# A change to a kernel

A Trainium2 kernel in Tile. Each change is traced through the code before it is run; then its result is given, and at the end why.

## The inputs

From the reference program:

~~~python
kernel_name = 'mk_adj_preln_d4_adj_256_8db07b'
~~~

The reference program's inputs, by name, type and shape:

~~~text
x: float32 [128, 64, 256]
adj: float32 [64, 64]
L0_gnn_Wg0: float32 [256, 256]
L0_gnn_bg0: float32 [256]
L0_gnn_Wg1: float32 [256, 256]
L0_gnn_bg1: float32 [256]
L0_gnn_Wih: float32 [4, 1024, 256]
L0_gnn_Whh: float32 [4, 1024, 256]
L0_gnn_bih: float32 [4, 1024]
L0_gnn_bhh: float32 [4, 1024]
L1_gnn_W_lin: float32 [256, 256]
L1_gnn_W_val: float32 [256, 256]
L1_gnn_a: float32 [4, 64]
L1_gnn_W_out: float32 [256, 256]
L1_gnn_src: int32 [512]
L1_gnn_dst: int32 [512]
L2_gnn_W1: float32 [512, 256]
L2_gnn_b1: float32 [512]
L2_gnn_g1: float32 [512]
L2_gnn_be1: float32 [512]
L2_gnn_W2: float32 [256, 512]
L2_gnn_b2: float32 [256]
L2_gnn_g2: float32 [256]
L2_gnn_be2: float32 [256]
L3_gnn_W: float32 [256, 256]
L3_gnn_a: float32 [512, 1]
~~~

## The kernel

This version passes the check below. Parts that the changes do not touch are left out, as marked.

~~~python
from contextlib import ExitStack
from itertools import chain
import concourse.bass as bass
import concourse.tile as tile
from concourse import mybir
from concourse.masks import make_identity
from concourse._compat import with_exitstack
F32 = mybir.dt.float32
BF16 = mybir.dt.bfloat16
I32 = mybir.dt.int32
AF = mybir.ActivationFunctionType
ALU = mybir.AluOpType
AX = mybir.AxisListType
P = 128
T = 64
D = 256
HEADS = 4
E = 512
NE = E // P
MAX_SKIP = 4
NEG = -1.0e30
CHUNK = 512
UNIT = 1024
GROUP = 2048
@with_exitstack
def gnn_stack_kernel(ctx: ExitStack, tc: tile.TileContext, a: dict, out: bass.AP):
    nc = tc.nc
    NTOK = out.shape[0]
    NCH = NTOK // CHUNK
    NGR = NTOK // GROUP
    const = ctx.enter_context(tc.tile_pool(name="const", bufs=1))
    dram = ctx.enter_context(tc.tile_pool(name="dram", bufs=1, space=bass.MemoryType.DRAM))
    stat = ctx.enter_context(tc.tile_pool(name="stat", bufs=4))
    hpool = ctx.enter_context(tc.tile_pool(name="hpool", bufs=2))
    psums = {"banks": None}
    def bank():
        return psums["now"].tile([P, 512], F32, tag="bank", name="bank", bufs=psums["banks"])
    def pair_bank():
        return psums["now"].tile([P, 2, 512], F32, tag="pair", name="pair", bufs=2)
    def mm(o, lhsT, rhs, start=True, stop=True):
        nc.tensor.matmul(o, lhsT, rhs, start=start, stop=stop)
    xa = [dram.tile([P, 4, D], F32, tag=f"xa{n}", name=f"xa{n}") for n in range(NCH)]
    xv_mem = [dram.tile([P, 4, D], F32, tag=f"xv{n}", name=f"xv{n}") for n in range(NCH)]
    xb = [dram.tile([P, 4, D], F32, tag=f"xb{n}", name=f"xb{n}") for n in range(NCH)]
    def token_tiles(ap, n=0):
        return ap[n * CHUNK : (n + 1) * CHUNK, :].rearrange("(i p) d -> p i d", p=P)
    bdA = const.tile([P, P], F32, tag="bdA", name="bdA")
    adj2 = const.tile([P, T], F32, tag="adj2", name="adj2")
    adjT2 = const.tile([P, T], F32, tag="adjT2", name="adjT2")
    nc.vector.memset(bdA, 0.0)
    ident = const.tile([P, P], F32, tag="ident", name="ident")
    make_identity(nc, ident)
    eps = const.tile([P, 1], F32, tag="eps", name="eps")
    nc.vector.memset(eps, 1e-5)
    def late(ins):
        tc.keep_in_program_order(ins)
    half_power = const.tile([P, 4], F32, tag="half_power", name="half_power")
    nc.gpsimd.memset(half_power, -0.5)
    class Norm:
        def __init__(self, xt, root_on_scalar=False, keep=late):
            self.xt, self.root_on_scalar, self.keep, self.h = xt, root_on_scalar, keep, None
            self.st = stat.tile([P, 4, 6], F32, tag="ln_st", name="ln_st")
            self.mv = stat.tile([P, 4, 2], F32, tag="ln_mv", name="ln_mv")
        def stats(self, i):
            self.keep(nc.vector.bn_stats(self.st[:, i, :], self.xt[:, i, :]))
            self.keep(nc.vector.bn_aggr(self.mv[:, i, :], self.st[:, i, :]))
        def roots(self):
            mv = self.mv
            rs = self.rs = stat.tile([P, 4], F32, tag="ln_rs", name="ln_rs")
            nm = self.nm = stat.tile([P, 4], F32, tag="ln_nm", name="ln_nm")
# ... lines 71 to 79 left out
        def scaled(self, i):
            if self.h is None:
                self.h = hpool.tile([P, 4, D], F32, tag="h", name="h")
            self.keep(
                nc.scalar.activation(
                    self.h[:, i, :],
                    self.xt[:, i, :],
                    AF.Relu,
                    bias=self.nm[:, i : i + 1],
                    scale=self.rs[:, i : i + 1],
                )
            )
        def all(self):
            for i in range(4):
                self.stats(i)
            self.roots()
            for i in range(4):
                self.scaled(i)
            return self.h
    def quarter_sums(v, s):
        a11, a12, a21, a22 = v[:, 0, :, 0, :], v[:, 1, :, 0, :], v[:, 0, :, 1, :], v[:, 1, :, 1, :]
        for o, x, y, op in (
            (s[:, 0], a21, a22, ALU.add),
            (s[:, 1], s[:, 0], a11, ALU.subtract),
            (s[:, 2], a12, s[:, 1], ALU.subtract),
            (a21, a11, a21, ALU.subtract),
        ):
            nc.gpsimd.tensor_tensor(o, x, y, op)
        return {1: a11, 2: a12, 3: s[:, 2], 4: a22, 5: s[:, 0], 6: s[:, 1], 7: a21}
    def aggregate(h, bd, dst):
        for c in range(2):
            p = bank()
            for i in range(4):
                mm(p[:, i * P : (i + 1) * P], h[:, i, c * P : (c + 1) * P], bd)
            nc.vector.tensor_copy(dst[:, c, :], p)
    def transpose_features(h, dst, ip, keep=None):
        p = bank()
        for i2 in range(2):
            for c in range(2):
                k = (i2 * 2 + c) * P
                ins = nc.tensor.transpose(p[:, k : k + P], h[:, 2 * ip + i2, c * P : (c + 1) * P], ident)
                if keep and k == 0:
                    keep(ins)
        nc.scalar.copy(
            dst[:, :, ip * 256 : (ip + 1) * 256].rearrange("p c (i t) -> p i c t", i=2),
            p.rearrange("p (i c t) -> p i c t", i=2, c=2),
        )
# ... lines 127 to 143 left out
    tab2 = ctx.enter_context(tc.tile_pool(name="tab2", bufs=1))
    bdH = tab2.tile([P, P], F32, tag="bdH", name="bdH")
    wext = tab2.tile([P, 2, D + 1], F32, tag="wext", name="wext")
    wa2 = tab2.tile([P, 2, T], F32, tag="wa2", name="wa2")
    mask3 = tab2.tile([P, T], F32, tag="mask3", name="mask3")
    def late_tables():
        with ExitStack() as setup:
            s2 = setup.enter_context(tc.tile_pool(name="s2", bufs=1, side="right"))
            nc.sync.dma_start(out=wext[:, :, :D], in_=a["W3"])
            w3T = s2.tile([P, 2, D], F32, tag="w3T", name="w3T")
            nc.sync.dma_start(out=w3T, in_=a["W3T"])
            a3 = s2.tile([P, 2, 2], F32, tag="a3", name="a3")
# ... lines 156 to 158 left out
            eye = s2.tile([P, T], F32, tag="eye", name="eye")
# ... lines 160 to 162 left out
            an = s2.tile([P, T], F32, tag="an", name="an")
            anT = s2.tile([P, T], F32, tag="anT", name="anT")
# ... lines 165 to 167 left out
            deg = s2.tile([P, 3], F32, tag="deg", name="deg")
            diag = s2.tile([P, T], F32, tag="diag", name="diag")
# ... lines 170 to 174 left out
            dinv = s2.tile([P, 1], F32, tag="dinv", name="dinv")
# ... lines 176 to 179 left out
            dinv_b = s2.tile([P, P], F32, tag="dinv_b", name="dinv_b")
# ... lines 181 to 206 left out
    tabs = l01.enter_context(tc.tile_pool(name="tabs", bufs=1))
    sd_hot = tabs.tile([P, E], F32, tag="sd_hot", name="sd_hot")
    logw = tabs.tile([P, E], F32, tag="logw", name="logw")
    first = tabs.tile([P, E], F32, tag="first", name="first")
    final = tabs.tile([P, E], F32, tag="final", name="final")
    keep = tabs.tile([P, E], F32, tag="keep", name="keep")
    iota = tabs.tile([P, E], F32, tag="iota", name="iota")
    afield = tabs.tile([P, 2, T], F32, tag="afield", name="afield")
    twins = tabs.tile([P, NE], F32, tag="twins", name="twins")
    row_of = tabs.tile([P, 2, NE], I32, tag="row_of", name="row_of")
    FIELD = 2 * (T * T + E)
    NF = NGR
    fields1 = [
        dram.tile([FIELD, T], F32, tag=f"field{k}", name=f"field1_{k}") for k in range(NF)
    ]
    def edge_tables():
        with ExitStack() as setup:
            s1 = setup.enter_context(tc.tile_pool(name="s1", bufs=1, side="right"))
            def wide(tag, dtype=F32):
                return s1.tile([P, E], dtype, tag=tag, name=tag)
            acol = s1.tile([P, 2], F32, tag="acol", name="acol")
# ... lines 228 to 230 left out
            ecol_i = s1.tile([P, 2, NE], I32, tag="ecol_i", name="ecol_i")
# ... lines 232 to 235 left out
            node_i = s1.tile([P, 1], I32, tag="node_i", name="node_i")
            for h in range(2):
                nc.gpsimd.iota(node_i[h * T : (h + 1) * T, :], pattern=[[1, 1]], base=0, channel_multiplier=1)
            index_i = s1.tile([P, NE], I32, tag="index_i", name="index_i")
# ... lines 240 to 248 left out
            node = s1.tile([P, 1], F32, tag="node", name="node")
# ... lines 250 to 256 left out
            ecol = s1.tile([P, 2, NE], F32, tag="ecol", name="ecol")
            nc.vector.tensor_copy(ecol, ecol_i)
            index = s1.tile([P, NE], F32, tag="index", name="index")
            nc.vector.tensor_copy(index, index_i)
            key = s1.tile([P, NE], F32, tag="key", name="key")
# ... lines 262 to 269 left out
            place = s1.tile([P, NE], F32, tag="place", name="place")
            moved = s1.tile([P, NE, E], F32, tag="moved", name="moved")
# ... lines 272 to 281 left out
            for k, end in enumerate((src, dst)):
                spread = s1.tile([P, NE, P], F32, tag="spread", name="spread")
# ... lines 284 to 297 left out
            pair = s1.tile([P, NE], F32, tag="pair", name="pair")
            nc.vector.tensor_copy(pair, p.rearrange("p (e k) -> p e k", k=P)[:, :, 0])
            yield
            earlier = s1.tile([P, NE], F32, tag="earlier", name="earlier")
            same = s1.tile([P, E], F32, tag="spread", name="same")
# ... lines 303 to 347 left out
    w0 = l0out.enter_context(tc.tile_pool(name="w0", bufs=1, side="right"))
    with ExitStack() as l0:
        wsp = l0.enter_context(tc.tile_pool(name="wsp", bufs=1))
        hTs0 = [w0.tile([P, 2, 2, UNIT], F32, tag=f"hT{k}", name=f"hT{k}") for k in range(NGR // 2)]
        hmem = {n: dram.tile([P, 2, CHUNK], F32, tag=f"hm{n}", name=f"hm{n}") for n in range(NCH // 2, NCH)}
        class Weights:
            def __init__(self, kind, w):
                bufs = 2 if kind == "ih" else 1
                t = wsp.tile([P, 2, 4, 2, P], F32, tag=f"w{kind}", name=f"w{kind}", bufs=bufs)
                s = wsp.tile([P, 3, 4, P], F32, tag=f"s{kind}", name=f"s{kind}", bufs=bufs)
# ... lines 358 to 370 left out
            def __call__(self, k, q):
                return self.of[k][:, q, :]
        bias = w0.tile([P, MAX_SKIP, 8], F32, tag="bias", name="bias")
        bias2 = w0.tile([P, MAX_SKIP, 8], F32, tag="bias2", name="bias2")
        ones = w0.tile([P, P], F32, tag="ones", name="ones")
        nc.vector.memset(ones, 1.0)
        weights = {}
        with ExitStack() as conv:
            psums["now"] = conv.enter_context(
                tc.tile_pool(name="psum0", bufs=8, space=bass.MemoryType.PSUM, reuse_waits="tile")
            )
            def cpool(name, bufs):
                return conv.enter_context(tc.tile_pool(name=name, bufs=bufs, reuse_waits="tile"))
# ... lines 384 to 387 left out
            def load_x(n):
                xt = xin.tile([P, 4, D], F32, tag="xin", name="xin")
                nc.sync.dma_start(out=xt, in_=token_tiles(a["x"], n))
                return xt
            coming = {0: xin.tile([P, 4, D], F32, tag="xin", name="xin")}
# ... lines 393 to 399 left out
            wg0 = wc.tile([P, 2, D], F32, tag="wg0", name="wg0")
            nc.sync.dma_start(out=wg0, in_=a["Wg0"])
            bg0 = wc.tile([P, 2], F32, tag="bg0", name="bg0")
            nc.scalar.dma_start(out=bg0, in_=a["bg0"])
            wg1 = wc.tile([P, 2, D], F32, tag="wg1", name="wg1")
            nc.sync.dma_start(out=wg1, in_=a["Wg1"])
            bg1 = wc.tile([P, D], F32, tag="bg1", name="bg1")
# ... lines 407 to 414 left out
            rsum = wc.tile([P, T], F32, tag="rsum", name="rsum")
# ... lines 416 to 419 left out
            def graph_convolutions(n):
# ... lines 421 to 424 left out
                aggT = g0.tile([P, 2, CHUNK], F32, tag="aggT", name="aggT")
                h1T = g0.tile([P, 2, CHUNK], F32, tag="h1T", name="h1T")
# ... lines 427 to 465 left out
                else:
                    dst = hop.tile([P, 2, CHUNK], F32, tag="hop", name="hop")
# ... lines 468 to 490 left out
        psl = l0.enter_context(
            tc.tile_pool(name="psuml", bufs=1, space=bass.MemoryType.PSUM, reuse_waits="tile")
        )
        psums["now"], psums["banks"] = psl, 2
        def lpool(name, bufs):
            return l0.enter_context(tc.tile_pool(name=name, bufs=bufs, reuse_waits="tile"))
        NMAX = 16 * (T // 3)
# ... lines 498 to 501 left out
        xres = l0out.enter_context(
            tc.tile_pool(name="xres", bufs=4, side="right", reuse_waits="tile")
        )
        class Step:
            def __init__(self, phase, w, g, b0, nb, t, state):
                self.phase, self.w, self.g, self.b0, self.nb, self.t, self.state = phase, w, g, b0, nb, t, state
                self.nw = T // w
                self.N = nb * self.nw
                self.hq = hTs0[g % 2].rearrange("p u k t -> p (u k) t")
                self.gates = (0, 2, 1, 3) if t else (0, 2, 3)
                self.act = {}
            def nodes(self, blocks, s):
                c0 = self.b0 * T
                if self.w == 3:
                    v = self.hq[:, blocks, c0 : c0 + self.nb * T].rearrange("p q (b t) -> p q b t", t=T)
                    return v[:, :, :, s : s + 61 : 3]
                return self.hq[:, blocks, c0 + s : c0 + self.nb * T - self.w + s + 1 : self.w]
            def as_nodes(self, ap):
                return ap.rearrange("p q (b n) -> p q b n", n=self.nw) if self.w == 3 else ap
            def prepare(self):
                N, t = self.N, self.t
                x = xop.tile([P, 7 * NMAX], F32, tag="x", name="xop")
# ... lines 524 to 562 left out
            def new_gate(self, q):
                N = self.N
                if self.w == 1:
                    ts = [gp.tile([P, 4 * NMAX], F32, tag="gate", name="gate")[:, : 2 * N] for _ in range(2)]
# ... lines 567 to 570 left out
                x = gp.tile([P, 4 * NMAX], F32, tag="gate", name="gate")[:, : 4 * N]
# ... lines 572 to 575 left out
            def func(self, q, out, in_, j):
                nc.scalar.activation(
                    out,
                    in_,
                    AF.Tanh if q == 2 else AF.Sigmoid,
                    bias=bias[:, self.w - 1, 2 * q + j : 2 * q + j + 1],
                )
            def gate(self, q):
                N = self.N
                pa = psl.tile([P, 512], F32, tag="pa", name="pa", bufs=3)
                pb = psl.tile([P, 512], F32, tag="bank", name="pb", bufs=2)
                pc = psl.tile([P, 512], F32, tag="pc", name="pc", bufs=3)
# ... lines 588 to 607 left out
            def gate_done(self, q):
# ... lines 609 to 614 left out
                if (q == 1) if t else (q == 2):
                    if not t and self.w > 1:
                        state["c"] = [cp.tile([P, 4 * NMAX], F32, tag="c", name="lstm_c")[:, : 4 * N]]
# ... lines 618 to 641 left out
                else:
                    h = hop.tile([P, 7 * NMAX], F32, tag="h", name="lstm_h")
# ... lines 644 to 661 left out
        def fetch_x(n):
            xt = xres.tile([P, 4, D], F32, tag="xres", name="xres")
            ins = nc.sync.dma_start(out=xt, in_=token_tiles(a["x"], n))
            if n >= NCH - NCH // 4:
                late(ins)
            return xt
        residual = {}
        def group_out(g, c):
            for u in range(2):
                n = 4 * g + 2 * u + c
                xt = residual.pop(n)
                for ip in range(2):
                    add_transposed(xt, 2 * ip, hTs0[g % 2][:, u], c * CHUNK + ip * 256)
                nc.gpsimd.dma_start(out=xa[n], in_=xt)
                if g < 2:
                    m = n + NCH // 2
                    nc.sync.dma_start(
                        out=hTs0[g][:, u, :, c * CHUNK : (c + 1) * CHUNK], in_=hmem[m]
                    )
        def first_norms1(norms):
            for step in range(8):
                if step < 4:
                    for i in range(2):
                        norms[step // 2].stats(step % 2 * 2 + i)
                    if step % 2:
                        norms[step // 2].roots()
                else:
                    for i in range(2):
                        norms[step // 2 - 2].scaled(step % 2 * 2 + i)
                yield
        def phase_over(ph):
            if ph + 2 < len(phases):
                later_weights.append((slot + 8, ph + 2))
            nxt = ph + 1 if ph + 1 < len(phases) and phases[ph + 1] > 1 else ph + 2
            if phases[ph] > 1 and nxt < len(phases):
                weights["hh", nxt] = Weights("hh", phases[nxt])
# ... lines 698 to 703 left out
        for slot in range(len(tasks) + 2):
            new = tasks[slot] if slot < len(tasks) else None
            if slot == len(tasks):
                for _ in norm_steps:
                    pass
                first_hT = gp.tile([P, 4 * NMAX], F32, tag="gate", name="hT1_first")
# ... lines 710 to 747 left out
            if old:
                (at, q, k), step = old[0], steps[old[0][0]]
                if k == len(step.gates) - 1:
                    if at + 1 == len(steps) or steps[at + 1].phase != step.phase:
                        phase_over(step.phase)
                    if step.phase == len(phases) - 1 and step.t == 1 and step.g == NGR - 1:
                        t_ = wsp.tile([P, 2, 4, 2, P], F32, tag="wih", name="x_first", bufs=2)
# ... lines 755 to 765 left out
    with ExitStack() as l1:
        psums["now"] = l1.enter_context(
            tc.tile_pool(name="psum1", bufs=4, space=bass.MemoryType.PSUM, reuse_waits="tile")
        )
        def pool(name, bufs):
            return l1.enter_context(tc.tile_pool(name=name, bufs=bufs, reuse_waits="tile"))
        KEPT = 4
# ... lines 773 to 776 left out
        lrp = pool("lrp", 6)
# ... lines 778 to 782 left out
        def load_x1(n, chunks=xa):
            xt = xin1.tile([P, 4, D], F32, tag="xin1", name="xin1")
            nc.sync.dma_start(out=xt, in_=chunks[n])
            return xt
        wlv = w1.tile([P, 2, 2 * D], F32, tag="wlv", name="wlv")
        nc.sync.dma_start(out=wlv[:, :, :D], in_=a["W_linT"])
        nc.sync.dma_start(out=wlv[:, :, D:], in_=a["W_valT"])
        wout = w1.tile([P, 2, D], F32, tag="wout", name="wout")
# ... lines 791 to 795 left out
        hTs, queries, values, scores, waiting = {}, {}, {}, {}, []
        vec, w12t = {}, {}
        def layer2_weights():
            w12 = ctx.enter_context(tc.tile_pool(name="w12", bufs=1, side="right"))
            w1T = w12.tile([P, 2, 512], F32, tag="w1T", name="w1T")
            nc.sync.dma_start(out=w1T, in_=a["W1T"])
            w2T = w12.tile([P, 4, D], F32, tag="w2T", name="w2T")
            nc.sync.dma_start(out=w2T, in_=a["W2T"])
            w1S = w12.tile([P, 3, 2, P], F32, tag="w1S", name="w1S")
            w1Q = quarter_sums(w1T.rearrange("p k (q j m) -> p k q j m", q=2, j=2), w1S)
            x_rs = w12.tile([P, NCH, 4], F32, tag="x_rs", name="x_rs")
            x_nm = w12.tile([P, NCH, 4], F32, tag="x_nm", name="x_nm")
            for name, width in (("b1", 4), ("g1", 4), ("be1", 4), ("b2", 2), ("g2", 2), ("be2", 2)):
                vec[name] = w12.tile([P, width], F32, tag=name, name=name)
                nc.sync.dma_start(out=vec[name], in_=a[name])
            w12t.update(w1T=w1T, w2T=w2T, w1Q=w1Q, x_rs=x_rs, x_nm=x_nm)
        def sums1(m, tiles):
            if m >= NCH:
                return
            if m not in norms1:
                norms1[m] = Norm(coming1.pop(m))
            for i in tiles:
                norms1[m].stats(i)
            if tiles[-1] == 3:
                norms1[m].roots()
        def turn1(m):
            if m >= NCH:
                return
            hTs[m] = t1.tile([P, 2, CHUNK], F32, tag="hT1", name="hT1")
            for ip in range(2):
                transpose_features(norms1[m].h, hTs[m], ip, late)
        def project(it):
            n, i = it // 4, it % 4
            if i == 0:
                kept = n >= NCH - KEPT
                values[n] = (later_pools["vk"] if kept else vp).tile([P, 4, D], F32, tag="xv", name="xv")
# ... lines 832 to 838 left out
            xq = queries[it] = t3.tile([P, D], F32, tag="xq", name="xq")
# ... lines 840 to 843 left out
        def gather(it, c):
            p = pair_bank()
            for par in range(2):
# ... lines 847 to 849 left out
                )
                if not par:
                    late(ins)
            lr = lrp.tile([P, 2, E], F32, tag="lr", name="lr")
            nc.scalar.copy(lr, p)
            nc.vector.scalar_tensor_tensor(lr, lr, 0.2, lr, ALU.mult, ALU.max)
            return lr
        def score(q, c, lrs):
            g, i = q // 8, q % 8
            if i == 0 and c == 0:
                scores[g] = bank()
            for j in range(4):
                ins = nc.tensor.matmul(
                    scores[g][32 * j : 32 * j + 32, :],
                    afield[:, c, 32 - 4 * i : 64 - 4 * i],
                    lrs[j % 2][:, j // 2, :],
                    start=i == 0 and c == 0,
                    stop=i == 7 and c == 1,
                )
                if not j:
                    late(ins)
        def edge_softmax(g):
            e = e1.tile([P, E], F32, tag="e", name="e")
            late(nc.vector.tensor_tensor(e, scores[g], logw, ALU.add))
            run = e1.tile([P, E], F32, tag="run", name="run")
# ... lines 875 to 883 left out
            yield
            late(nc.vector.tensor_tensor_scan(run, keep, e, 0.0, ALU.mult, ALU.add))
            yield
            late(nc.vector.tensor_tensor_scan(
# ... lines 888 to 904 left out
            attn = e1.tile([P, NE, P], F32, tag="attn", name="attn")
# ... lines 906 to 913 left out
            else:
# ... lines 915 to 919 left out
                ))
            sent = []
            dense[g] = attp.tile([P, T, T], F32, tag="dense", name="dense")
            if g == NGR - 1:
                yield
            for par in range(2):
                for ec in range(NE):
# ... lines 927 to 931 left out
                    )
                    for earlier in sent:
                        tc.declare_no_dep(ins.ins, earlier.ins, reason="different rows")
                    sent.append(ins)
                    if g == NGR - 1:
                        tc.add_manual_dep(
# ... lines 938 to 942 left out
                        if len(sent) in (3, 6):
                            yield
                    elif ec % 2:
                        yield
            back = nc.gpsimd.dma_start(
# ... lines 948 to 952 left out
            for ins in sent:
                tc.add_manual_dep(
# ... lines 955 to 959 left out
        def fetch(n):
            if n in values:
                xv = values.pop(n)
            else:
                xv = vp.tile([P, 4, D], F32, tag="xv", name="xv_in")
                nc.sync.dma_start(out=xv, in_=xv_mem[n])
            if n < NCH - 3:
                xt = later_pools["xo"].tile([P, 4, D], F32, tag="xo", name="xo")
            else:
                if n < NCH - 1:
                    t = t1.tile([P, 2, CHUNK], F32, tag="hT1", name="xo_last")
                else:
                    t = w1.tile([P, 2, 2 * D], F32, tag="wlv", name="xo_last")
                xt = t.rearrange("p c t -> p (c t)").rearrange("p (i d) -> p i d", d=D)
            nc.sync.dma_start(out=xt, in_=xa[n])
            fetched[n] = (xv, xt)
        def turn_attention(n):
            g, m = n // 4, n % 4
            att = later_pools["attc"].tile([P, 2, 8, T], F32, tag="att", name="att")
            for o in range(2):
                late(
                    (nc.vector.tensor_copy if o else nc.scalar.copy)(
                        att[:, o, :, :],
                        dense[g][:, :, o * 32 + m * 8 : o * 32 + m * 8 + 8].rearrange("p s r -> p r s"),
                    )
                )
            turned[n] = att
        def weigh(n):
            (xv, xt), att = fetched.pop(n), turned.pop(n)
            yT = yp.tile([P, 8, 2, T], F32, tag="yT", name="yT")
            p = pair_bank()
            for c in range(2):
                for i in range(4):
                    for h2 in range(2):
                        for par in range(2):
                            r = slice(par * T, (par + 1) * T)
                            hd = 2 * c + h2
                            ins = nc.tensor.matmul(
                                p[h2 * T : (h2 + 1) * T, par, (c * 4 + i) * T : (c * 4 + i + 1) * T],
                                xv[r, i, hd * T : (hd + 1) * T],
                                att[r, i % 2, i // 2 * 4 + hd, :],
                                start=True,
                                stop=True,
                            )
                            if c + i + h2 + par == 0:
                                late(ins)
            last_weigh[0] = ins
            nc.scalar.copy(
                yT.rearrange("p k o t -> p o k t"), p.rearrange("p o (k t) -> p o k t", t=T)
            )
            return xt, yT
        def put_out(n, xt, yT):
            for b in range(2):
                p = bank()
                for i in (2 * b, 2 * b + 1):
                    for c in range(2):
                        ins = nc.tensor.matmul(
                            p[:, i % 2 * D : (i % 2 + 1) * D],
                            yT[:, c * 4 + i, :, :].rearrange("p r t -> p (r t)"),
                            wout[:, c, :],
                            start=c == 0,
                            stop=c == 1,
                        )
                        if i + c == 0:
                            late(ins)
                x2 = xt[:, 2 * b : 2 * b + 2, :].rearrange("p i d -> p (i d)")
                nc.vector.tensor_tensor(x2, p, x2, ALU.add)
            stores.append((n, xt))
            unnormed.append((n, xt))
        def sums(n, xt, keep=False):
            st = stat.tile([P, 4, 6], F32, tag="ln_st", name="ln_st")
            mv = stat.tile([P, 4, 2], F32, tag="ln_mv", name="ln_mv")
            for i in range(4):
                nc.vector.bn_stats(st[:, i, :], xt[:, i, :])
                nc.vector.bn_aggr(mv[:, i, :], st[:, i, :])
            rs, nm = w12t["x_rs"][:, n, :], w12t["x_nm"][:, n, :]
            ins = nc.gpsimd.tensor_scalar(rs, mv[:, :, 1], 1e-5, None, ALU.add)
            if keep:
                late(ins)
            nc.gpsimd.tensor_tensor(rs, rs, half_power, ALU.pow)
            nc.gpsimd.tensor_tensor(nm, mv[:, :, 0], rs, ALU.mult)
            nc.gpsimd.tensor_scalar(nm, nm, -1.0, None, ALU.mult)
        behind = []
        def step_behind():
            while behind:
                try:
                    next(behind[0])
                    return
                except StopIteration:
                    behind.pop(0)
        def finish_behind():
            while behind:
                step_behind()
        NT = NTOK // P
        last_weigh = [None]
        dense, fetched, turned, weighed, stores, unnormed = {}, {}, {}, [], [], []
        LAST = NCH - 4
        def values_of(n, hold=False):
            one = (n, *weigh(n))
            if n in (6, 7):
                step_behind()
            elif n == 8:
                finish_behind()
            if n + 2 < NCH:
                fetch(n + 2)
            if n == LAST:
                turn_attention(n + 1)
            if n + 2 < NCH and not LAST <= n + 2 < LAST + 2:
                turn_attention(n + 2)
            flush_stores()
            flush_values()
            if n + 1 == LAST:
                turn_attention(LAST)
            weighed.append(one)
            if not hold:
                for _ in range(2 if n > 6 else 4):
                    if unnormed:
                        sums(*unnormed.pop(0), 8 <= n < 11)
        def flush_stores():
            while stores:
                m, xt = stores.pop()
                nc.sync.dma_start(out=xb[m], in_=xt)
        def flush_values():
            if weighed:
                put_out(*weighed.pop())
        def next_score():
            q, c, lrs = waiting.pop(0)
            score(q, c, lrs)
            if q % 8 == 7 and c == 1:
                behind.append(edge_softmax(q // 8))
        def edges(q):
            n, odd = q // 2, q % 2
            tiles = (2 * q, 2 * q + 1)
            waiting.append((q, 0, [gather(it, 0) for it in tiles]))
            step_behind()
            for it in tiles:
                if it + 2 < NT:
                    project(it + 2)
            if last_outs:
                group_out(*last_outs.pop(0))
            if not odd:
                turn1(n + 1)
                sums1(n + 2, (2, 3))
                if 3 < n + 3 < NCH:
                    coming1[n + 3] = load_x1(n + 3)
            elif n + 2 < NCH:
                for k in range(4):
                    norms1[n + 2].scaled(k)
            step_behind()
            waiting.append((q, 1, [gather(it, 1) for it in tiles]))
            step_behind()
            if odd:
                sums1(n + 3, (0, 1))
            while len(waiting) > (1 if q < NT // 2 - 1 else 0):
                next_score()
            if q == NT // 2 - 9:
                for k in range(2):
                    fetch(k)
# ... lines 1118 to 1123 left out
        for q in range(NT // 2):
            edges(q)
            if q == 1:
                l0out.close()
                layer2_weights()
                for name, bufs in (("vk", KEPT), ("xo", 4), ("attc", 3)):
                    later_pools[name] = pool(name, bufs)
            last_one = q == NT // 2 - 1
            for _ in range(4 if last_one else 0):
                step_behind()
            if q >= NT // 2 - 8 and q % 2:
                values_of((q - NT // 2 + 8) // 2, last_one)
        first_x2 = {n: load_x1(n, xb) for n in range(2)}
        h2 = {}
        def scale_x(n, xt, keep=late):
            h2[n] = hpool.tile([P, 4, D], F32, tag="h", name="h")
            for i in range(4):
                keep(
                    nc.scalar.activation(
                        h2[n][:, i, :],
                        xt[:, i, :],
                        AF.Relu,
                        bias=w12t["x_nm"][:, n, i : i + 1],
                        scale=w12t["x_rs"][:, n, i : i + 1],
                    )
                )
        for n in range(4, NCH):
            if n == 4:
                for _ in range(7):
                    step_behind()
            if n == 6:
                step_behind()
            values_of(n, 4 <= n < 8)
            if n - 10 in first_x2:
                scale_x(n - 10, first_x2.pop(n - 10))
        flush_stores()
        flush_values()
        flush_stores()
        while unnormed:
            sums(*unnormed.pop(0))
    l01.close()
    w1T, w2T, w1Q, x_rs, x_nm = (w12t[k] for k in ("w1T", "w2T", "w1Q", "x_rs", "x_nm"))
    with ExitStack() as l2:
        def pool2(name, bufs):
            return l2.enter_context(tc.tile_pool(name=name, bufs=bufs, reuse_waits="tile"))
# ... lines 1169 to 1171 left out
        def load_x2(n):
            xt = xin2.tile([P, 4, D], F32, tag="xin2", name="xin2")
            nc.sync.dma_start(out=xt, in_=xb[n])
            return xt
        class Fold:
            def __init__(self, stats, parts, bias, gamma, beta, tag):
                self.stats, self.vecs = stats, (bias, gamma, beta)
                for name, width in (("mv", 2), ("scale", 1), ("shift", 1), ("mean", 1)):
                    shape = [P, parts, 2] if width == 2 else [P, parts]
                    setattr(self, name, w2p.tile(shape, F32, tag=name + tag, name=name + tag))
# ... lines 1182 to 1195 left out
        w2S = w2p.tile([P, 3, 2, P], F32, tag="w2S", name="w2S")
        w2Q = quarter_sums(w2T.rearrange("p (q k) (j m) -> p k q j m", q=2, j=2), w2S)
        stats1 = w2p.tile([P, 4, NCH, 6], F32, tag="stats1", name="stats1")
        stats2 = w2p.tile([P, 2, NCH, 6], F32, tag="stats2", name="stats2")
        fold1 = Fold(stats1, 4, vec["b1"], vec["g1"], vec["be1"], "1")
        fold2 = Fold(stats2, 2, vec["b2"], vec["g2"], vec["be2"], "2")
        hs = [
            [hsp.tile([P, 2, CHUNK], F32, tag="hs", name=f"h{n}_{k}") for k in range(2)]
            for n in range(NCH)
        ]
        with ExitStack() as dense2:
            ps2 = dense2.enter_context(
                tc.tile_pool(name="psum2", bufs=1, space=bass.MemoryType.PSUM, reuse_waits="tile")
            )
            psums["now"], psums["banks"] = ps2, 2
            def product(parts, targets):
                first_one = True
                for i, (lhs, x, last_one) in enumerate(parts):
                    for k, p, first_ in targets:
                        ins = nc.tensor.matmul(
                            p, lhs[k], x[k], start=first_, stop=last_one, skip_group_check=True
                        )
                        if first_one:
                            late(ins)
                        first_one = False
                    targets = [(k, p, False) for k, p, _ in targets]
            def quarters(parts, dst, ready, split=False):
                pa = ps2.tile([P, 512], F32, tag="pa", name="pa", bufs=3)
                pb = ps2.tile([P, 512], F32, tag="bank", name="pb", bufs=2)
                pc = ps2.tile([P, 512], F32, tag="pc", name="pc", bufs=3)
                if split:
                    product(parts[:1], ((1, pa, True), (2, pb, True), (7, pc, True)))
                    yield
                    product(parts[1:], ((1, pa, False), (2, pb, False)))
                else:
                    product(parts, ((1, pa, True), (2, pb, True)))
                nc.scalar.copy(dst[0, 0], pa)
                nc.vector.tensor_tensor(dst[0, 0], pb, dst[0, 0], ALU.add)
                ready(0, 0)
                yield
                product(parts, ((6, pa, False),))
                nc.scalar.copy(dst[1, 0], pa)
                if split:
                    product(parts[1:], ((7, pc, False),))
                else:
                    product(parts, ((7, pc, True),))
                nc.scalar.copy(dst[1, 1], pc)
                yield
                product(parts, ((5, pa, False),))
# ... lines 1245 to 1247 left out
                product(parts, ((3, pa, False),))
                nc.scalar.copy(dst[0, 1], pa)
                ready(0, 1)
                product(parts, ((4, pc, False),))
                nc.vector.tensor_tensor(dst[1, 0], pc, dst[1, 0], ALU.add)
                ready(1, 0)
            def right_sums(b11, b21, b12, b22, t1, t3, t2, t4):
                nc.vector.tensor_tensor(t1, b12, b11, ALU.subtract)
                nc.vector.tensor_tensor(t3, b22, b12, ALU.subtract)
                nc.vector.tensor_tensor(t2, b22, t1, ALU.subtract)
                nc.vector.tensor_tensor(t4, b21, t2, ALU.subtract)
                return {1: b11, 2: b21, 3: b22, 4: t4, 5: t1, 6: t2, 7: t3}
            side, rights = {}, {}
            NP = NCH // 2
            with ExitStack() as first_dense:
                sides1 = first_dense.enter_context(tc.tile_pool(name="sides1", bufs=2, reuse_waits="tile"))
                def aggregated(n):
                    pr, u = n // 2, n % 2
                    if not u:
                        if pr % 3 < 2:
                            v = sides1.tile([P, 7, CHUNK], F32, tag="side", name="side")
# ... lines 1269 to 1280 left out
                def first_layer(pr, m2):
                    lhs = {k: v[:, m2, :] for k, v in w1Q.items()}
                    dst = {(j, u): hs[2 * pr + u][m2][:, j, :] for j in range(2) for u in range(2)}
                    def ready(j, u):
                        nc.vector.bn_stats(stats1[:, 2 * m2 + j, 2 * pr + u, :], dst[j, u])
                    return quarters([(lhs, rights[pr], True)], dst, ready)
# ... lines 1287 to 1311 left out
                def relu(pr, kb):
                    for u in range(2):
                        for k in range(2):
                            m = 2 * kb + k
                            v = hs[2 * pr + u][kb][:, k, :]
                            nc.scalar.activation(
                                v,
                                v,
                                AF.Relu,
                                bias=fold1.shift[:, m : m + 1],
                                scale=fold1.scale[:, m : m + 1],
                            )
                early = xin2.tile([P, 2, CHUNK], F32, tag="xin2", name="early")
                def begin(pr):
                    relu(pr, 0)
                    n0, n1 = hs[2 * pr][0], hs[2 * pr + 1][0]
                    t3 = early[:, pr, :]
                    nc.vector.tensor_tensor(t3, n1[:, 1, :], n1[:, 0, :], ALU.subtract)
                    rights[pr, 0] = {1: n0[:, 0, :], 2: n0[:, 1, :], 3: n1[:, 1, :], 7: t3}
# ... lines 1331 to 1335 left out
            tri = dense2.enter_context(tc.tile_pool(name="tri", bufs=2, reuse_waits="tile"))
            tris = {}
            def more_sums(pr, kb):
                if pr not in tris:
                    tris[pr] = tri.tile([P, 6, CHUNK], F32, tag="tri", name="tri")
                b11, b21, b12, b22 = (hs[2 * pr + u][kb][:, k, :] for u in range(2) for k in range(2))
                t1, t3, t2 = (tris[pr][:, 3 * kb + i, :] for i in range(3))
                t4 = b12 if kb else tri.tile([P, CHUNK], F32, tag="t4", name="t4", bufs=4)
                rights[pr, kb] = right_sums(b11, b21, b12, b22, t1, t3, t2, t4)
            def second_layer(pr, split):
                parts = [({k: v[:, kb, :] for k, v in w2Q.items()}, Late(pr, kb), kb == 1) for kb in range(2)]
                n0, n1 = hs[2 * pr][0], hs[2 * pr + 1][0]
                dst = {(0, 0): n0[:, 0, :], (1, 0): n0[:, 1, :], (1, 1): n1[:, 0, :], (0, 1): n1[:, 1, :]}
                def ready(j, u):
                    nc.vector.bn_stats(stats2[:, j, 2 * pr + u, :], dst[j, u])
                return quarters(parts, dst, ready, split)
            class Late:
                def __init__(self, *at):
                    self.at = at
                def __getitem__(self, k):
                    return rights[self.at][k]
# ... lines 1357 to 1389 left out
        ps3 = l2.enter_context(
            tc.tile_pool(name="psum3", bufs=4, space=bass.MemoryType.PSUM, reuse_waits="tile")
# ... lines 1392 to 1396 left out
        for k in range(2):
            f = t4.tile([P, 4, P], F32, tag=f"field{k}", name=f"field{k}", bufs=1)
# ... lines 1399 to 1401 left out
        def as_tokens(t):
            return t.rearrange("p c t -> p (c t)").rearrange("p (i d) -> p i d", i=4)
        def fetch(n):
            xts[n] = as_tokens(hs[n][1])
            nc.sync.dma_start(out=xts[n], in_=xb[n])
        def first_norm():
            xt, v = xts[0], hs[0][0]
            o = os3[0]
            st = stat.tile([P, 4, 6], F32, tag="ln_st", name="ln_st")
            mv = stat.tile([P, 4, 2], F32, tag="ln_mv", name="ln_mv")
            rs = stat.tile([P, 4], F32, tag="ln_rs", name="ln_rs")
            nm = stat.tile([P, 4], F32, tag="ln_nm", name="ln_nm")
            h = norms[0] = as_tokens(v)
            hT = t2.tile([P, 2, CHUNK], F32, tag="aggT2", name="hT3")
# ... lines 1416 to 1424 left out
            def add(ip):
                p = bank()
                for i in range(2):
                    for c in range(2):
                        k = (2 * ip + i) * P
                        ins = nc.tensor.transpose(
                            p[:, (2 * i + c) * P : (2 * i + c + 1) * P], o[:, c, k : k + P], ident
                        )
                        if i + c == 0:
                            late(ins)
                flat = xt[:, 2 * ip : 2 * ip + 2, :].rearrange("p i d -> p (i d)")
                late(nc.vector.tensor_tensor(flat, p, flat, ALU.add))
            def sums(ip):
                i2 = slice(2 * ip, 2 * ip + 2)
                for i in (2 * ip, 2 * ip + 1):
                    late(nc.vector.bn_stats(st[:, i, :], xt[:, i, :]))
                    late(nc.vector.bn_aggr(mv[:, i, :], st[:, i, :]))
                late(nc.scalar.activation(rs[:, i2], mv[:, i2, 1], AF.Sqrt, bias=eps))
            def root(ip):
                i2 = slice(2 * ip, 2 * ip + 2)
                late(nc.vector.reciprocal(rs[:, i2], rs[:, i2]))
                late(nc.vector.scalar_tensor_tensor(
                    nm[:, i2], mv[:, i2, 0], -1.0, rs[:, i2], ALU.mult, ALU.mult
                ))
                for i in (2 * ip, 2 * ip + 1):
                    late(nc.scalar.activation(
                        h[:, i, :], xt[:, i, :], AF.Identity, bias=nm[:, i : i + 1], scale=rs[:, i : i + 1]
                    ))
# ... lines 1453 to 1478 left out
        def scale_o(n):
            half = (0, 1) if n % 2 == 0 else (1, 0)
            o = os3[n] = xin2.tile([P, 2, CHUNK], F32, tag="xin2", name="o")
            v = hs[n][0]
            for c in range(2 if n else 0):
                late(nc.gpsimd.tensor_scalar(
                    o[:, c, :], v[:, half[c], :], scale2[:, c : c + 1], shift2[:, c : c + 1], ALU.mult, ALU.add
                ))
        def second_norm(n):
# ... lines 1488 to 1499 left out
            st = stat.tile([P, 4, 6], F32, tag="ln_st", name="ln_st")
            mv = stat.tile([P, 4, 2], F32, tag="ln_mv", name="ln_mv")
# ... lines 1502 to 1504 left out
            rs = stat.tile([P, 4], F32, tag="ln_rs", name="ln_rs")
            yield
            nm = stat.tile([P, 4], F32, tag="ln_nm", name="ln_nm")
# ... lines 1508 to 1526 left out
        def features(n):
# ... lines 1528 to 1533 left out
            hT = hT3[n] = t2.tile([P, 2, CHUNK], F32, tag="aggT2", name="hT3")
# ... lines 1535 to 1540 left out
        def project3(n, tiles):
            if n not in att3:
                wh = t4.tile([P, 4, D + 1], F32, tag="wh", name="wh", bufs=3)
# ... lines 1544 to 1555 left out
        def dense_scores(n):
# ... lines 1557 to 1562 left out
            e = t4.tile([P, 4, T], F32, tag="e3", name="e3")
# ... lines 1564 to 1571 left out
            nmx = stat.tile([P, 4], F32, tag="nmx3", name="nmx3")
            nc.vector.tensor_reduce(nmx, e, AX.X, ALU.max, negate=True)
            den = stat.tile([P, 4], F32, tag="den3", name="den3")
# ... lines 1575 to 1580 left out
        def turn(n):
            e = att3[n][1]
            p = bank()
            for i in range(4):
                nc.tensor.transpose(p[:T, i * P : (i + 1) * P], e[:, i, :], ident)
            f = att3[n][1] = fields[n % 2]
            for h in range(2):
                r = slice(h * T, (h + 1) * T)
                (nc.scalar.copy if h else nc.vector.tensor_copy)(
                    f[r, :, r], p[:T, :].rearrange("p (i j) -> p i j", i=4)[:, :, r]
                )
# ... lines 1592 to 1652 left out
    def rows(w):
        return w.reshape(-1, 128, w.shape[-1]).transpose(1, 0, 2)
    def column(v):
        return v.reshape(-1, 128).T
    def gates(w):
        return w.transpose(0, 2, 1).reshape(4, 2, 128, 1024).transpose(2, 0, 1, 3)
# ... lines 1659 to 1689 left out
def kernel(**inputs):
# ... lines 1691 to 1696 left out
    for name, v in laid.items():
        arrays[f"in_{name}"] = v
        args[name] = nc.dram_tensor(
# ... lines 1700 to 1702 left out
    out = nc.dram_tensor("out_x", laid["x"].shape, F32, kind="ExternalOutput").ap()
# ... lines 1704 to 1708 left out
~~~

## The check

Each version is built for the chip and then run in the instruction-level simulator with its race detector on. The run must end, and the outputs must be finite and agree with the reference within bounds. A version can fail by a data race, a semaphore race, a deadlock, NaN or inf, wrong values, a read of memory that it has not written, or a refusal by the build. The simulator fills memory that was never written with NaN and refuses most reads of bytes that still belong to an earlier tile. Tile gives a tile its slot at its first write; tiles of one tag take their slots in the order in which the code first writes them, while other ready work may be reordered; a deadlock over slots is found when the kernel is built. The race detector takes semaphore waits and drains, with what follows from them, as order. Queue order serves between TensorE's matmuls and transposes, except in the row-tile case below; on another engine it does not order a compute instruction's write after an earlier compute instruction's read, whatever the distance. It also counts as data races, when nothing orders them, two engines on one PSUM bank and 32-partition quadrant, reads included; two matmuls from different row tiles of one tiling mode into one bank and quadrant; and two Pool instructions in which different Q7 cores both read or both write the same 16 partitions, the cores being counted from each operand's start partition. A wait on an engine's compute instruction covers its earlier compute instructions. Most reads of SBUF or PSUM bytes last written under another tensor's name are refused, padding included.

## Change 1, to the kernel above

~~~diff
--- before.py
+++ after.py
@@ -940,7 +940,7 @@
                             mybir.DependencyInfo(mybir.DependencyClass.Sync, mybir.DependencyReason.DATA),
                             reason="weights first",
                         )
-                        if len(sent) in (3, 6):
+                        if len(sent) == 5:
                             yield
                     elif ec % 2:
                         yield
@@ -963,29 +963,35 @@
             else:
                 xv = vp.tile([P, 4, D], F32, tag="xv", name="xv_in")
                 nc.sync.dma_start(out=xv, in_=xv_mem[n])
-            if n < NCH - 3:
+            fetched[n] = xv
+            if n < 7 or n > LAST:
+                fetch_x1(n)
+        def fetch_x1(n):
+            if n < 7:
                 xt = later_pools["xo"].tile([P, 4, D], F32, tag="xo", name="xo")
             else:
-                if n < NCH - 1:
+                if n <= LAST:
+                    t = lrp.tile([P, 2, E], F32, tag="lr", name="xo_late")
+                elif n < NCH - 1:
                     t = t1.tile([P, 2, CHUNK], F32, tag="hT1", name="xo_last")
                 else:
                     t = w1.tile([P, 2, 2 * D], F32, tag="wlv", name="xo_last")
                 xt = t.rearrange("p c t -> p (c t)").rearrange("p (i d) -> p i d", d=D)
             nc.sync.dma_start(out=xt, in_=xa[n])
-            fetched[n] = (xv, xt)
+            fetched_x[n] = xt
         def turn_attention(n):
             g, m = n // 4, n % 4
             att = later_pools["attc"].tile([P, 2, 8, T], F32, tag="att", name="att")
             for o in range(2):
                 late(
-                    (nc.vector.tensor_copy if o else nc.scalar.copy)(
+                    (nc.vector.tensor_copy if o and n not in (5, 6, 7, LAST) else nc.scalar.copy)(
                         att[:, o, :, :],
                         dense[g][:, :, o * 32 + m * 8 : o * 32 + m * 8 + 8].rearrange("p s r -> p r s"),
                     )
                 )
             turned[n] = att
         def weigh(n):
-            (xv, xt), att = fetched.pop(n), turned.pop(n)
+            xv, att = fetched.pop(n), turned.pop(n)
             yT = yp.tile([P, 8, 2, T], F32, tag="yT", name="yT")
             p = pair_bank()
             for c in range(2):
@@ -1007,9 +1013,10 @@
             nc.scalar.copy(
                 yT.rearrange("p k o t -> p o k t"), p.rearrange("p o (k t) -> p o k t", t=T)
             )
-            return xt, yT
-        def put_out(n, xt, yT):
-            for b in range(2):
+            return (yT,)
+        def put_out(n, yT, halves=(0, 1)):
+            xt = fetched_x[n]
+            for b in halves:
                 p = bank()
                 for i in (2 * b, 2 * b + 1):
                     for c in range(2):
@@ -1024,13 +1031,16 @@
                             late(ins)
                 x2 = xt[:, 2 * b : 2 * b + 2, :].rearrange("p i d -> p (i d)")
                 nc.vector.tensor_tensor(x2, p, x2, ALU.add)
-            stores.append((n, xt))
-            unnormed.append((n, xt))
+            if halves[-1]:
+                stores.append((n, xt))
+                unnormed.append((n, xt))
         def sums(n, xt, keep=False):
             st = stat.tile([P, 4, 6], F32, tag="ln_st", name="ln_st")
             mv = stat.tile([P, 4, 2], F32, tag="ln_mv", name="ln_mv")
             for i in range(4):
-                nc.vector.bn_stats(st[:, i, :], xt[:, i, :])
+                ins = nc.vector.bn_stats(st[:, i, :], xt[:, i, :])
+                if keep and i == 0:
+                    late(ins)
                 nc.vector.bn_aggr(mv[:, i, :], st[:, i, :])
             rs, nm = w12t["x_rs"][:, n, :], w12t["x_nm"][:, n, :]
             ins = nc.gpsimd.tensor_scalar(rs, mv[:, :, 1], 1e-5, None, ALU.add)
@@ -1052,13 +1062,15 @@
                 step_behind()
         NT = NTOK // P
         last_weigh = [None]
+        fetched_x = {}
         dense, fetched, turned, weighed, stores, unnormed = {}, {}, {}, [], [], []
         LAST = NCH - 4
         def values_of(n, hold=False):
             one = (n, *weigh(n))
-            if n in (6, 7):
+            if n == 6:
                 step_behind()
-            elif n == 8:
+                put_out(*split.pop(), (1,))
+            elif n == 7:
                 finish_behind()
             if n + 2 < NCH:
                 fetch(n + 2)
@@ -1067,14 +1079,19 @@
             if n + 2 < NCH and not LAST <= n + 2 < LAST + 2:
                 turn_attention(n + 2)
             flush_stores()
-            flush_values()
+            if n == 5:
+                split.extend(weighed)
+                put_out(*weighed.pop(), (0,))
+                step_behind()
+            else:
+                flush_values()
             if n + 1 == LAST:
                 turn_attention(LAST)
             weighed.append(one)
             if not hold:
                 for _ in range(2 if n > 6 else 4):
                     if unnormed:
-                        sums(*unnormed.pop(0), 8 <= n < 11)
+                        sums(*unnormed.pop(0), 7 <= n < 11)
         def flush_stores():
             while stores:
                 m, xt = stores.pop()
@@ -1082,6 +1099,7 @@
         def flush_values():
             if weighed:
                 put_out(*weighed.pop())
+        split = []
         def next_score():
             q, c, lrs = waiting.pop(0)
             score(q, c, lrs)
@@ -1132,7 +1150,7 @@
             for _ in range(4 if last_one else 0):
                 step_behind()
             if q >= NT // 2 - 8 and q % 2:
-                values_of((q - NT // 2 + 8) // 2, last_one)
+                values_of((q - NT // 2 + 8) // 2, q >= NT // 2 - 3)
         first_x2 = {n: load_x1(n, xb) for n in range(2)}
         h2 = {}
         def scale_x(n, xt, keep=late):
@@ -1151,9 +1169,10 @@
             if n == 4:
                 for _ in range(7):
                     step_behind()
-            if n == 6:
-                step_behind()
-            values_of(n, 4 <= n < 8)
+            values_of(n, 4 <= n < 7)
+            if n < 7:
+                for k in (2 * n - 1, 2 * n):
+                    fetch_x1(k)
             if n - 10 in first_x2:
                 scale_x(n - 10, first_x2.pop(n - 10))
         flush_stores()
~~~

### Trace

1. The hunks in order.
- `edge_softmax`: the last group's scatter loop yields once (`len(sent) == 5`) instead of twice.
- `fetch` splits into `fetch` (xv) and `fetch_x1` (xt). Tag "xo" serves n < 7, tag "lr" of `lrp` serves 7..LAST, "hT1" and "wlv" serve the rest.
- `turn_attention`: for n in 5, 6, 7, LAST both copies go to ScalarE (SBUF `dense` to `att`).
- `weigh` returns only `yT`.
- `put_out` takes `halves`, reads `fetched_x[n]`, and queues the store after half 1.
- `sums` adds `late` on the first `bn_stats`.
- `values_of`: the `behind` steps move, chunk 4's `put_out` splits over n = 5 and 6, and `keep` covers 7..10.
- `split` is a new list.
- The `edges` loop holds `sums` for `q >= NT // 2 - 3`.
- The tail loop holds for n = 4..6 and calls `fetch_x1(2n-1)`, `fetch_x1(2n)`.

2. Sizes. `hTs0[g % 2]` with `NGR // 2` tiles gives NGR = 4, so NTOK = 8192, NCH = 16, LAST = 12, NT = 64 and q runs 0..31. `values_of` 0..3 run at q = 25, 27, 29, 31.

3. Is every xt fetched before `put_out` needs it? `fetch(0)`, `fetch(1)` run at q = 23. `values_of(n)` calls `fetch(n+2)`, so xt 2..6 come from n = 0..4 and xt 13..15 from n = 11..13. The tail gives n=4: 7, 8; n=5: 9, 10; n=6: 11, 12. `put_out(m)` runs inside `values_of(m+1)`, so 7 is first needed at n = 8. All sixteen keys exist in time, each written by `dma_start(out=xt, in_=xa[n])`.

4. Shapes of "xo_late". `[P, 2, E]` is 1024 fp32, the same size as `lr`, and it rearranges to `[P, 4, 256]`, fully written by the DMA. No pool grows. The six tiles 7..12 meet `pool("lrp", 6)` exactly. The last `lr` tiles are read by `score`, and at q = 31 `while len(waiting) > 0` drains them before the tail loop. No later "lr" tile exists, so no tile of that tag waits on 7..12 to release.

5. Slots of "xo" (bufs 4). An xt releases after its store and its `sums`. Trace of stores and sums:
- n=0: fetch 2; nothing to put out.
- n=1 (q=27, hold false since 27 < 29): fetch 3; `put_out(0)`; `sums(0)`.
- n=2 (q=29, now held): fetch 4, then `flush_stores` stores 0; `put_out(1)`.
- n=3 (held): fetch 5, store 1, `put_out(2)`.
- n=4 (held): fetch 6, store 2, `put_out(3)`.
- n=5: store 3; `put_out(4, (0,))`.
- n=6: `put_out(4, (1,))`, store 4, `put_out(5)`.
- n=7 (first unheld): `sums(1)`, `sums(2)`.

Tile 4 needs tile 0's slot: `sums(0)` is done, and store 0 needs only `put_out(0)`. Tile 5 needs tile 1's slot, free only after `sums(1)` at n = 7. Tile 6 needs tile 2's slot, free after `sums(2)` at n = 7. In the passing code `sums(1)` ran at n = 2, so tile 5 had a slot early.

6. Can `sums(1)` and `sums(2)` be scheduled early? Their data is ready at n = 2 and 3, and other ready work may be reordered. The call is now `sums(*unnormed.pop(0), 7 <= n < 11)`, so at n = 7 `keep` is true. The new line `if keep and i == 0: late(ins)` applies `tc.keep_in_program_order` to the first VectorE `bn_stats`. By its name, this keeps that instruction behind VectorE work traced before it. The last of it is `put_out(6)`'s `nc.vector.tensor_tensor(x2, p, x2, ALU.add)`, traced at n = 7, which reads xt 6. That closes a cycle: the DMA into xt 5 waits for a slot, the slot waits for `sums(1)`'s `bn_stats`, that waits behind the add of `put_out(6)`, the add waits for the DMA into xt 6, and that DMA, first written later in code order, comes after the one into xt 5.

7. Could another slot serve tile 5? Live "xo" tiles are 1, 2, 3 and 4. `unnormed` pops two per trip in order: n=7 takes 1, 2; n=8 takes 3, 4. Both trips have `keep` true, so all four releases lie behind a pinned `bn_stats` traced after `put_out(5)`. Tile 0's slot went to tile 4, since tiles of one tag are first written in code order. No slot is left for tile 5.

8. Does the passing code contradict step 6? There `sums` ran unheld at n = 1, 2 (tiles 0, 1), then from n = 8 with tiles 2, 3. Tile 6 needed tile 2's slot and `put_out(6)` was traced at n = 7, before `sums(2)` at n = 8. So the passing code already relied on those `bn_stats` being hoisted. Its only pin was on the GpSimd `tensor_scalar`, which reads `mv` and not xt, so the xt release did not depend on it. The new pin falls on an instruction that reads xt, which removes that freedom. How far `keep_in_program_order` reaches is not printed, and the Trainium skill does not say. If it orders only among pinned instructions, the matmul pinned in `put_out(6)` and similar ones are on TensorE and the cycle is less direct. The pinned VectorE copy of `turn_attention` at n = 7 (chunk 9, o = 1) then precedes it and needs an "attc" slot freed by `weigh`, which does not need xt; that path alone gives no cycle.

9. The count of "xo": was it changed to cover this? The diff leaves `("xo", 4)` untouched. Seven tiles share four slots, with five (1..5) live at `put_out(5)`.

10. The split. At n = 5 `weighed` holds `(4, yT)`; `split` copies it and half 0 runs with `halves[-1] == 0`, so no store is queued. At n = 6 half 1 runs after `weigh(6)`, so `yT` 4, 5, 6 are live together. The bufs of `yp` are in left-out lines. With fewer than three, `weigh(6)`'s copy would wait for half 1's matmuls, which Tile can order; no wrong value follows, and each half adds once.

11. `finish_behind` moves to n = 7, while `turn_attention(12)` reads `dense[3]` at n = 11, well after it. The body of `edge_softmax` is partly left out. ScalarE copying SBUF to SBUF is legal, and the same call already served o = 0.

12. Weighing. Values, shapes and first writes hold. The fault that follows from the printed lines is the slot cycle of steps 5 to 7: xt 5 has no "xo" slot until a program-ordered `bn_stats` that stands behind the reader of xt 6, whose DMA comes after xt 5's. The doubt is the reach of the pin. The forecast is a deadlock over slots, found when the kernel is built.

Verdict before the run: it deadlocks (chance of passing: 30 in 100).

### Result

The version deadlocked.

~~~text
DeadlockException: Deadlock detected!
Tile xo_9492 (needed by I-9493, InstDMACopy from kernel.py::980) is waiting for a slot of tag 'xo' (without tag= or offset=, a tile's tag is its name) of pool 'xo' (bufs=4); all of that tag's slots are held by xo_8806, xo_8979, xo_9145, xo_9337.
Tile bank_9852 (needed by I-9853, InstMatmult from kernel.py::1023) is waiting for a slot of tag 'bank' (without tag= or offset=, a tile's tag is its name) of pool 'psum1' (bufs=4); all of that tag's slots are held by bank_9704, bank_9710, bank_9771, bank_9777.
If the tiles on a line above must be live at the same time, raise bufs= for their tag or give some of them another tag.
  line 1723, in kernel: with tile.TileContext(nc) as tc:
~~~

## Trying a fix

Steps 5 to 7 found it: `xo_9492` is chunk 5; chunks 1 to 4 hold the slots. `bank_9852` opens `put_out(7)` behind the banks of `put_out(5)` and `put_out(6)`. `sums(1)` and `sums(2)` must stay hoistable, so `keep` has to start at n = 8.

~~~diff
--- before.py
+++ after.py
@@ -1092,5 +1092,5 @@
                 for _ in range(2 if n > 6 else 4):
                     if unnormed:
-                        sums(*unnormed.pop(0), 7 <= n < 11)
+                        sums(*unnormed.pop(0), 8 <= n < 11)
         def flush_stores():
             while stores:
~~~

With `sums(1)` and `sums(2)` unpinned, their statistics can run as soon as chunks 1 and 2 are complete, so chunks 5 and 6 get slots and the banks drain. The first pinned sums are of chunks 3 and 4, whose slots no later "xo" tile needs. Chunks 7 to 12 fit six "lr" slots. The message shows the split of chunk 4 already passed. The left-out counts of "hT1" and a hidden race remain as risks. Chance of passing: 83 in 100.

The patched version passed the check.

The pass bears out that starting `keep` at n = 8 cures the fault; it did not run on a chip. What is given up is the pin at n = 7, on VectorE and GpSimd. "`keep` has to start at n = 8" is too strong: only the `bn_stats` pin stood before an "xo" release. The message prints no chunk numbers; that `xo_9492` is chunk 5 and that the split of chunk 4 had passed are read from the order and spacing of the tile numbers.

## Why change 1 failed

The message shows the deciding rule at work: an "xo" tile is written only when one of the tag's four slots is free, and a slot is free only after its tile's last reader. Where no other slot of the tag can come free first, that reader may therefore not be pinned behind work that needs the new tile. Before the change, the `late` in `sums` was on the GpSimd `tensor_scalar`, which reads `mv` and not xt, so each `bn_stats` stayed free to run ahead.

On a chip. The build stops while the instructions are being ordered, so no program exists and nothing reaches a chip.

The trace in hindsight. Steps 5 to 7 decided it. Step 9 undercounts: `fetch(6)` is traced at n = 4, so in code order six tiles, 1..6, want a slot at `put_out(5)`, not five; the verdict does not turn on it. Step 6 rested on a guess from the name `keep_in_program_order`; the deadlock, and the pass once the pin at n = 7 was gone, settle step 8's doubt that the pin reaches far enough, though no message prints the edge. Steps 10 and 11 rested on left-out lines (`yp` bufs, `edge_softmax`); the patched version keeps those changes and passed. The trace did not foresee the "bank" line, nor close a cycle on the slot of chunk 6 itself, which step 5 states comes late; unpinning `sums(2)` along with `sums(1)` covers it.

To carry over. When a change delays the last reader of a pooled tile or pins it in program order, list which tiles hold each slot of the tag when the next tile's first consumer is traced, and check that at least one of their releases is not held behind that consumer by a pin or a dependency. A release that is only traced later, and may be reordered, is no fault: the patched version still traces `sums(1)` after `put_out(5)`.
